# A change to a kernel

A Trainium2 kernel in raw Bass. Each change is traced through the code before it is run; then its result is given, and at the end why.

## The inputs

From the reference program:

~~~python
kernel_name = 'mk_xattn_ffn_d4_seqx_r8_7108c0'
~~~

The reference program's inputs, by name, type and shape:

~~~text
x: float32 [4, 512, 128]
ctx_1024: float32 [4, 77, 128]
mask_BxS2_bk0: bool [4, 77]
L0_xattn_Wq: float32 [128, 1024]
L0_xattn_Wk: float32 [128, 1024]
L0_xattn_Wv: float32 [128, 1024]
L0_xattn_Wo: float32 [1024, 128]
L0_xattn_bo: float32 [128]
L0_ffn_norm_weight: float32 [128]
L0_ffn_gate_weight: bfloat16 [8, 128]
L0_ffn_gate_bias: bfloat16 [8]
L0_ffn_mlp1_weight: bfloat16 [8, 256, 128]
L0_ffn_mlp1_bias: bfloat16 [8, 256]
L0_ffn_mlp2_weight: bfloat16 [8, 128, 128]
L0_ffn_mlp2_bias: bfloat16 [8, 128]
L1_xattn_wq_w: float32 [128, 128]
L1_xattn_wq_b: float32 [128]
L1_xattn_wk_w: float32 [128, 128]
L1_xattn_wk_b: float32 [128]
L1_xattn_wv_w: float32 [128, 128]
L1_xattn_wv_b: float32 [128]
L1_xattn_dense_w: float32 [128, 128]
L1_xattn_dense_b: float32 [128]
L1_ffn_Wr: float32 [128, 8]
L1_ffn_W1: float32 [8, 128, 512]
L1_ffn_W2: float32 [8, 512, 128]
L2_xattn_W: float32 [128, 256]
L2_xattn_b: float32 [128]
L2_ffn_W1: float32 [8, 128, 512]
L2_ffn_b1: float32 [8, 512]
L2_ffn_W2: float32 [8, 512, 128]
L2_ffn_b2: float32 [8, 128]
L3_xattn_W: float32 [128, 128]
L3_xattn_b: float32 [128]
L3_ffn_gate_w: float32 [8, 128]
L3_ffn_w1: float32 [8, 128, 128]
L3_ffn_w2: float32 [8, 128, 128]
L3_ffn_w3: float32 [8, 128, 128]
L3_ffn_w1s: float32 [1, 128, 128]
L3_ffn_w2s: float32 [1, 128, 128]
L3_ffn_w3s: float32 [1, 128, 128]
~~~

## The kernel

This version passes the check below. Parts that the changes do not touch are left out, as marked.

~~~python
import math
import numpy as np
import concourse.bass as bass
from concourse import mybir
from contextlib import ExitStack
F32 = mybir.dt.float32
BF16 = mybir.dt.bfloat16
U8 = mybir.dt.uint8
I32 = mybir.dt.int32
ALU = mybir.AluOpType
ACT = mybir.ActivationFunctionType
AXX = mybir.AxisListType.X
P = 128
B, SEQ, D = 4, 512, 128
G, J = B, SEQ // P
T = G * J
# ... lines 17 to 23 left out
E = 8
# ... lines 25 to 88 left out
def build(nc, A, out):
    ctx = ExitStack()
    with ctx:
# ... lines 92 to 94 left out
        def sem(name):
            stage, _, signal = name.partition("_")
# ... lines 97 to 101 left out
        def at(name, n):
            stage, _, signal = name.partition("_")
            base = 1 if name in FROM_ONE or (stage in STAGES and signal in FROM_ONE) else 0
            for s, count in SIGNALS.get(signal, ()) if stage in STAGES else ():
                if s == stage:
                    return sem(name), n + base
                base += count
            assert stage not in STAGES or signal not in SIGNALS, name
            return sem(name), n + base
# ... lines 111 to 124 left out
        identb = sb("identb", [P, P], BF16)
# ... lines 126 to 215 left out
        onesb = sb("onesb", [P, P], BF16)
# ... lines 217 to 264 left out
        def b4(i):
            return bank[i][:, :].rearrange("p (j n) -> p j n", j=4)
# ... lines 267 to 284 left out
        def _(sp):
# ... lines 286 to 368 left out
        def _(pool):
# ... lines 370 to 375 left out
            c(pool.tensor_copy(identb[:, :], ident[:, :]))
# ... lines 377 to 385 left out
            c(pool.memset(onesb[:, :], 1.0))
            c(pool.affine_select(out=lower[:, :], in_=onesb[:, :], compare_op=ALU.is_gt, fill=0.0,
# ... lines 388 to 409 left out
            def residual_bias(name, bias, g):
                pool.wait_ge(*at(name + "_ln", G))
                pool.tensor_tensor(X4(g), X4(g), boB[:, bias, :].unsqueeze(1).to_broadcast([P, J, D]),
                                   ALU.add).then_inc(sem(name + "_xb"), 1)
            def attention(name, bias):
                def scale(g, j):
                    t = J * g + j
                    pool.wait_ge(*at(name + "_rs", t + 1))
                    pool.tensor_tensor(prb[:, j, :].rearrange("p (h m) -> p h m", h=H),
                                       prb[:, j, :].rearrange("p (h m) -> p h m", h=H),
                                       rs[:, j % 2, :].unsqueeze(2).to_broadcast([P, H, M]),
# ... lines 421 to 466 left out
            def dispatch1(g):
                pool.wait_ge(*at("f1_idx", g + 1))
                for t in range(J * g, J * (g + 1)):
                    pool.indirect_dma_start(out=rows1, out_offset=bass.IndirectOffsetOnAxis(ap=idx[:, t:t + 1], axis=0),
                                            in_=xr[:, t, :], in_offset=None).then_inc(sem("f1_put"), 16)
# ... lines 472 to 483 left out
            pool.tensor_copy(b2first[:, :], b2pair[:, 0, :]).then_inc(sem("b2p"), 1)
            pool.wait_ge(*at("b2p", 1))
            for e in range(E):
                pool.tensor_tensor(b2pair[:, e, :], b2pair[:, e, :], b2pair[:, e + 1, :] if e + 1 < E else b2first[:, :],
                                   ALU.add).then_inc(sem("b2p"), 1)
                pool.wait_ge(*at("b2p", e + 2))
# ... lines 490 to 494 left out
            for g in range(G):
                pool.wait_ge(*at("a2_ln", g + 1))
                pool.tensor_tensor(X4(g), X4(g), rowc[:, g, :].unsqueeze(1).to_broadcast([P, J, D]),
# ... lines 498 to 500 left out
            one_bc = ones1[:, :].to_broadcast([P, F])
# ... lines 502 to 518 left out
        def _(pe):
# ... lines 520 to 528 left out
            def mm(o, l, r, start=True, stop=True):
                return pe.matmul(o, l, r, start=start, stop=stop)
# ... lines 531 to 537 left out
            for a in range(2):
                k = begin(J_WQ + a)
                for c in range(4):
                    i = pe.transpose(b4(k)[:, c, :], wq[:, (4 * a + c) * P:(4 * a + c + 1) * P], ident[:, :])
# ... lines 542 to 554 left out
            for a in range(4):
                i = pe.transpose(b4(k)[:, a, :], w4r[:, a, :], ident[:, :])
# ... lines 557 to 568 left out
            for b in range(B):
                for q in range(4):
                    k = begin(J_VW + 4 * b + q)
                    for a, h in enumerate(HORD[4 * q:4 * q + 4]):
                        o = DH0 * (h % 2)
                        i = mm(b4(k)[0:M, a, :], vT[o:o + DH0, h // 2, b * M:(b + 1) * M], wo[o:o + DH0, h // 2, :])
                    end(i)
            pe.wait_ge(*at("vmask", B + 1))
            for b in range(B + 1):
                k = begin(J_VB + b)
                src = vmask[:, b, :] if b < B else omask
                for q in range(3):
                    i = pe.transpose(b4(k)[0:PW, q, :], src[:, q * PW:(q + 1) * PW], ident[:, :])
# ... lines 582 to 584 left out
            for a in range(3):
                i = pe.transpose(b4(k)[:, a, :], w3r[:, a, :], ident[:, :])
# ... lines 587 to 592 left out
            for a in range(2):
                k = begin(J_M1 + a)
                for c in range(8):
                    n = 8 * a + c
                    i = pe.transpose(bb(k)[:, c, :], m1r[:, n // 2, (n % 2) * P:(n % 2 + 1) * P], identb[:, :])
                end(i)
            k = begin(J_M2)
            for c in range(E):
                i = pe.transpose(bb(k)[:, c, :], m2r[:, c, :], identb[:, :])
            end(i)
            k = begin(J_SMB)
            pe.transpose(bb(k)[:, 0, 0:E], gw0r[:, :], identb[0:E, 0:E])
            for a in range(2):
                i = pe.transpose(bb(k)[:, 0, E * (a + 1):E * (a + 2)], m1br[:, a:2 * P:2], identb[0:E, 0:E])
# ... lines 607 to 610 left out
            for b in range(B):
                i = mm(b4(k)[:, b, :], csB[:, b, :], w3T[:, 1, :])
# ... lines 613 to 617 left out
            def turn(name):
                for g in range(G):
# ... lines 620 to 622 left out
                    for j in range(J):
                        i = pe.transpose(b4(6 + g % 2)[:, j, :], xn[:, J * g + j, :], ident[:, :])
                    i.then_inc(sem(name + "_xt"), 1)
            def attention(name, keys, vals):
# ... lines 627 to 634 left out
                def turned(g, j, first, last=False):
                    t = J * g + j
                    pe.wait_ge(*(at(name + "_last", 1) if last else at(name + "_p", t + 1)))
                    for q in range(3):
                        if not first:
                            pe.wait_ge(*at(name + "_pte", 4 * t - 3 + (q if q < 2 else 3)))
                        for k in range(4 * q, min(4 * q + 4, NK)):
                            i = pe.transpose(b4(3 + q)[0:CH[k], k % 4, :], prb[:, j, k * P:k * P + CH[k]], ident[:, :])
# ... lines 643 to 676 left out
            def narrow_attention():
# ... lines 678 to 712 left out
                def maxima_turned(g):
                    pe.wait_ge(*at("a1_nm", g + 1))
                    for j in range(J):
                        i = pe.transpose(bb(4)[:, j, :], nmb[:, j, :, :].rearrange("p r q -> p (r q)"), identb[:, :])
# ... lines 717 to 733 left out
                def dense(g):
# ... lines 735 to 737 left out
                    for j in range(J):
                        i = mm(b4(6)[:, j, :], attT[:, j * P:(j + 1) * P], w4T[:, 3, :])
# ... lines 740 to 781 left out
            def f1_tokens(g):
# ... lines 783 to 785 left out
                for j in range(J):
                    i = pe.transpose(b4(TURN1[g])[:, j, :], xn[:, J * g + j, :], ident[:, :])
# ... lines 788 to 795 left out
            def f1_ranks(g):
# ... lines 797 to 801 left out
                if g:
                    mm(o, onesb[:, :], ohs[:, g, :].unsqueeze(1).to_broadcast([P, J, E]), False, False)
                for n in range(1, J):
                    i = mm(o[:, n:J, :], onesb[:, :], ohb[:, 0, J * g:J * (g + 1) - n, :], False, n == J - 1)
# ... lines 806 to 808 left out
            for g in range(G):
# ... lines 810 to 812 left out
                for j in range(J):
                    i = pe.transpose(bb(6 + g % 2)[:, j, :], nrm[:, J * g + j, :], identb[:, :])
# ... lines 815 to 821 left out
            def weight_rows(name):
                pe.wait_ge(*at(name + "_cs", 1))
                for a in range(2):
                    for t in range(8):
                        i = pe.transpose(bb(4 + a)[0:C3, t, :], Csp[:, 8 * a + t, :], identb[:, :])
# ... lines 827 to 837 left out
            def f0_down(g, e):
# ... lines 839 to 841 left out
                for j in range(J):
                    i = mm(b4(6)[:, j, :], hid[:, e % 4, j * P:(j + 1) * P], m2T[:, e, :], e == 0 and j == 0,
                           e == E - 1 and j == J - 1)
                i.then_inc(sem("f0_dn"), 1)
                if e == 0:
                    for j in range(J):
                        mm(b4(6)[:, j, :], CT.rearrange("p (t n) -> p t n", t=T)[:, J * g + j, :], m2row[:, :],
# ... lines 849 to 855 left out
                    f0_spread(g, e)
                    if e >= 3:
                        f0_down(g, e - 3)
                    elif not first:
                        f0_down(g - 1, E - 3 + e)
            for g in range(G):
                f0_group(g, g == 0)
            f0_down(G - 1, E - 3)
            f0_down(G - 1, E - 2)
            f0_down(G - 1, E - 1)
            pe.wait_ge(*at("f0_x", G))
            narrow_attention()
            def rank(name):
                pe.wait_ge(*at(name + "_pre", 1))
                o = bank[4][:, 0:T * E]
                mm(o, lower[:, :], ohb[:, 0, :, :].rearrange("p t e -> p (t e)"), True, False)
                mm(o, onesb[:, :], ohb[:, 1, :, :].rearrange("p t e -> p (t e)"), False, True)
                mm(bank[3][:, 0:E], onesb[:, :], ohb[:, 0, T - 1, :], True, False)
                mm(bank[3][:, 0:E], onesb[:, :], ohb[:, 1, T - 1, :], False, True).then_inc(sem(name + "_rk"), 1)
            def turn_rows(name, srt, n):
                for g in range(0, n, 4):
                    pe.wait_ge(*at(f"{name}_xs{g // 4}", 16))
                    if g >= 8:
                        pe.wait_ge(*at(name + "_bte", g // 4 - 1))
                    for k in range(g, min(g + 4, n)):
                        i = pe.transpose(b4(6 + g // 4 % 2)[:, k - g, :], srt[:, k, 0:D], ident[:, :])
                    i.then_inc(sem(name + "_bt"), 1)
            def experts1():
                def up(i, a):
                    pe.wait_ge(*at("f1_w1", 2 * i + a + 1))
                    for q in range(2):
                        if later(i):
                            pe.wait_ge(*at("f1_h", 4 * i + 2 * a + q - 3))
                        for c in range(2):
                            r = mm(bank[2 * a + q][:, c * CAP:(c + 1) * CAP],
                                   wsel1[:, a, (2 * q + c) * P:(2 * q + c + 1) * P],
                                   srtT[:, 0:T * P].rearrange("p (u n) -> p u n", n=CAP)[:, 2 * i + a, :])
                        r.then_inc(sem("f1_up"), 1)
                def down(i, a, last=False):
                    pe.wait_ge(*at("f1_w2", 2 * i + a + 1))
                    pe.wait_ge(*at("f1_h", 4 * i + 2 * a + 2))
                    if later(i):
                        pe.wait_ge(*at("f1_y", 2 * i + a - 1))
                    for r in range(2):
                        for c in range(FC):
                            x = mm(b4(4 + a)[:, r, :], hid1[:, a, c, r * P:(r + 1) * P], wsel2[:, a, c, :],
                                   c == 0, c == FC - 1)
                    x.then_inc(sem("f1_dn"), 1)
                up(0, 0)
                up(0, 1)
                down(0, 0)
                with pe.Fori(1, E // 2) as i:
                    up(i, 0)
                    down(i - 1, 1)
                    up(i, 1)
                    down(i, 0)
                down(E // 2 - 1, 1)
            def experts2():
                def up(k, a):
                    pe.wait_ge(*at("f2_w1", 2 * k + a + 1))
                    if later(k):
                        pe.wait_ge(*at("f2_h", 2 * k + a - 1))
                    for c in range(FC):
                        r = mm(b4(a)[:, c, :], wsel1[:, a, c * P:(c + 1) * P],
                               srtT[:, :].rearrange("p (k n) -> p k n", n=P)[:, k, :])
                    r.then_inc(sem("f2_up"), 1)
                def down(k, a):
                    pe.wait_ge(*at("f2_w2", 2 * k + a + 1))
                    pe.wait_ge(*at("f2_h", 2 * k + a + 1))
                    if later(k):
                        pe.wait_ge(*at("f2_y", 2 * k + a - 1))
                    for c in range(FC):
                        x = mm(bank[4 + a][:, 0:D], hid2[:, a, c, :], wsel2[:, a, c, :], c == 0, c == FC - 1)
                    x.then_inc(sem("f2_dn"), 1)
                up(0, 0)
                up(0, 1)
                down(0, 0)
                with pe.Fori(1, NBLK) as k:
                    up(k, 0)
                    down(k - 1, 1)
# ... lines 936 to 941 stand in the diff
            pe.wait_ge(*at("f1_y", E))
            turn("a2")
            for g in range(G):
                pe.wait_ge(*at("a2_xte", g + 1))
                for j in range(J):
                    i = mm(b4(g)[:, j, :], xnT[:, g, j * P:(j + 1) * P], w3T[:, 0, :])
                i.then_inc(sem("a2_out"), 1)
            pe.wait_ge(*at("a2_x", G))
            rank("f2")
            turn_rows("f2", srt2, NBLK)
            pe.wait_ge(*at("f2_bte", 6))
            experts2()
            pe.wait_ge(*at("f2_y", 2 * NBLK))
            def a3_tokens(g):
                pe.wait_ge(*at("a3_ln", g + 1))
                if g:
                    pe.wait_ge(*at("a3_xte", g))
                for j in range(J):
                    i = pe.transpose(b4(6)[:, j, :], xn[:, J * g + j, :], ident[:, :])
                i.then_inc(sem("a3_xt"), 1)
            def a3_queries(g):
                pe.wait_ge(*at("a3_xte", g + 1))
                if g >= 2:
                    pe.wait_ge(*at("a3_qe", g - 1))
                mm(bank[4 + g % 2][:, :], w3T[:, 2, :], xnT[:, g, :]).then_inc(sem("a3_q"), 1)
            def a3_scores(g):
                pe.wait_ge(*at("a3_qe", g + 1))
                if g >= 2:
                    pe.wait_ge(*at("a3_sub", g - 1))
                for j in range(J):
                    i = mm(bank[2 + g % 2][:, j * M:(j + 1) * M], que2[:, g % 2, j * P:(j + 1) * P],
                           ypT[:, g * M:(g + 1) * M])
                i.then_inc(sem("a3_sc"), 1)
            def a3_turned(g):
                pe.wait_ge(*at("a3_exp", g + 1))
                if g:
                    pe.wait_ge(*at("a3_pte", g))
                for j in range(J):
                    i = pe.transpose(b4(7)[0:M, j, :], p3[:, g, j, :], ident[:, :])
                i.then_inc(sem("a3_pt"), 1)
            def a3_values(g):
                pe.wait_ge(*at("a3_pte", g + 1))
                if g >= 2:
                    pe.wait_ge(*at("a3_av", g - 1))
                for j in range(J):
                    i = mm(b4(g % 2)[:, j, :], prT[0:M, g % 2, j * P:(j + 1) * P], ctxr[:, g, :])
                i.then_inc(sem("a3_out"), 1)
            for s in range(G + 4):
                if s < G:
                    a3_tokens(s)
                if 1 <= s <= G:
                    a3_queries(s - 1)
                if 2 <= s <= G + 1:
                    a3_scores(s - 2)
                if 3 <= s <= G + 2:
                    a3_turned(s - 3)
                if s >= 4:
                    a3_values(s - 4)
            def f3_tokens(g):
                pe.wait_ge(*at("f3_ln", g + 1))
                pe.wait_ge(*(at("f3_xte", g) if g else at("a3_pte", G)))
                for j in range(J):
                    i = pe.transpose(b4(7)[:, j, :], xn[:, J * g + j, :], ident[:, :])
                i.then_inc(sem("f3_xt"), 1)
            def f3_logits(k):
                o = bank[5] if k == 0 else bank[7]
                tiles = range(T)[GATES[k]]
                pe.wait_ge(*at("f3_xte", tiles[-1] // J + 1))
                for n, t in enumerate(tiles):
                    i = mm(o[:, n * E:(n + 1) * E], xnT[:, t // J, (t % J) * P:(t % J + 1) * P], gw3T[:, :])
                i.then_inc(sem("f3_lg"), 1)
            def f3_rows(k):
                pe.wait_ge(*at("f3_cs", min(k, 1) + 1))
                if k:
                    pe.wait_ge(*at("f3_lge", 2))
                    pe.wait_ge(*at("f3_cte", k))
                for n, t in enumerate((range(0, 4), range(4, 12), range(12, 16))[k]):
                    i = pe.transpose(bb(7 if k else 4)[0:C3, n, :], Csp[:, t, :], identb[:, :])
                i.then_inc(sem("f3_ct"), 1)
            def f3_up(n):
# ... lines 1022 to 1032 left out
            def f3_down(n):
# ... lines 1034 to 1037 left out
                for j in range(J):
                    i = mm(b4(6)[:, j, :], hid[:, s, j * P:(j + 1) * P], w2_l3[:, e, :], e in (0, E) and j == 0,
# ... lines 1040 to 1080 left out
        def _(act):
# ... lines 1082 to 1093 left out
            for a in range(2):
                k = ready(J_WQ + a)
                ev(wqT[:, 4 * a:4 * a + 4, :], b4(k))
# ... lines 1097 to 1103 left out
            ev(w4T[:, :, :], b4(k))
# ... lines 1105 to 1114 left out
            for b in range(B):
                for q in range(4):
                    k = ready(J_VW + 4 * b + q)
                    r = HORD[4 * q]
                    ev(vstage[:, b, r:r + 7:2, :], b4(k)[0:M, :, :])
            act.wait_ge(*at("vw_out", 16 * B))
            for b in range(B):
                k = ready(J_VB + b)
                ev(vals1[:, b, :, :], b4(k)[0:PW, 0:3, :])
            k = ready(J_VB + B)
            ev(ones32, b4(k)[0:PW, 0:3, 0:32])
            k = ready(J_W3)
            ev(w3T[:, :, :], b4(k)[:, 0:3, :])
# ... lines 1128 to 1140 left out
            ev(rowc[:, :, :], b4(k), 1.0 / M)
# ... lines 1142 to 1152 left out
            def attention(name):
# ... lines 1154 to 1157 left out
                def evac(g, j, first):
# ... lines 1159 to 1161 left out
                    for q in range(3):
# ... lines 1163 to 1166 left out
                        else:
                            act.activation(prT[:, j % 2, 8 * P:9 * P], b4(5)[:, 0, :], ACT.Copy
                                           ).then_inc(sem(name + "_pte"), 1)
                            act.activation(prT[0:CH[9], j % 2, 9 * P:10 * P], b4(5)[0:CH[9], 1, :], ACT.Copy
# ... lines 1171 to 1238 left out
            def f0_rounded(g):
# ... lines 1240 to 1242 left out
                act.activation(accb[:, :, :], b4(6), ACT.Copy).then_inc(sem("f0_ob"), 1)
# ... lines 1244 to 1276 left out
            def relu2(k, a):
# ... lines 1278 to 1281 left out
                for c in range(FC):
                    i = act.activation(hid2[:, a, c, :], b4(a)[:, c, :], ACT.Relu,
# ... lines 1284 to 1291 left out
            for s in range(G + 4):
# ... lines 1293 to 1312 left out
                if s >= 4:
# ... lines 1314 to 1316 left out
                    for j in range(J):
                        i = act.activation(xn[:, J * g + j, :], b4(g % 2)[:, j, :], ACT.Copy,
# ... lines 1319 to 1353 left out
        def _(dve):
            def bc3(ap, shape, ax):
                return ap.unsqueeze(ax).to_broadcast(shape)
# ... lines 1357 to 1576 left out
            def narrow_attention(following):
# ... lines 1578 to 1598 left out
                def add(g):
                    dve.wait_ge(*at("a1_de", g + 1))
                    dve.wait_ge(*at("a1_xb", g + 1))
                    dve.tensor_tensor(grp(X[:, :, :], g), b4(6), grp(X[:, :, :], g), ALU.add
# ... lines 1603 to 1649 left out
            def f1_placed(g):
# ... lines 1651 to 1659 left out
                dve.tensor_tensor(idx[:, ts], gs[:, 6, ts], tok[:, ts], ALU.add).then_inc(sem("f1_idx"), 1)
# ... lines 1661 to 1689 left out
            dve.tensor_tensor(lg[:, :, :], lg[:, :, :], bc3(gs[:, 0, :], [P, T, E], 2), ALU.subtract
                              ).then_inc(sem("f1_gap"), 1)
# ... lines 1692 to 1704 left out
            def result1(i, a):
                dve.wait_ge(*at("f1_dn", 2 * i + a + 1))
                copy_at(res1.rearrange("p (u r) d -> p u r d", r=2)[:, 2 * i + a, :, :], b4(4 + a)[:, 0:2, :]
# ... lines 1708 to 1721 left out
            for g in range(G):
                dve.wait_ge(*at("a2_out", g + 1))
                dve.wait_ge(*at("a2_xb", g + 1))
                dve.tensor_tensor(grp(X[:, :, :], g), b4(g), grp(X[:, :, :], g), ALU.add).then_inc(sem("a2_x"), 1)
# ... lines 1726 to 1766 left out
            dve.wait_ge(*at("b2p", E + 1))
# ... lines 1768 to 1852 left out
            def f3_sum(n):
# ... lines 1854 to 1858 left out
                dve.tensor_tensor(grp(X[:, :, :], g), b4(6), grp(X[:, :, :], g), ALU.add
# ... lines 1860 to 1941 left out
~~~

## The check

Each version is built for the chip and then run in the instruction-level simulator with its race detector on. The run must end, and the outputs must be finite and agree with the reference within bounds. A version can fail by a data race, a semaphore race, a deadlock, NaN or inf, wrong values, a read of memory that it has not written, or a refusal by the build. The simulator fills memory that was never written with NaN and refuses most reads of bytes that still belong to an earlier tile. The race detector takes semaphore waits and drains, with what follows from them, as order. Queue order serves between TensorE's matmuls and transposes, except in the row-tile case below; on another engine it does not order a compute instruction's write after an earlier compute instruction's read, whatever the distance. It also counts as data races, when nothing orders them, two engines on one PSUM bank and 32-partition quadrant, reads included; two matmuls from different row tiles of one tiling mode into one bank and quadrant; and two Pool instructions in which different Q7 cores both read or both write the same 16 partitions, the cores being counted from each operand's start partition. A wait on an engine's compute instruction covers its earlier compute instructions. Most reads of SBUF or PSUM bytes last written under another tensor's name are refused, padding included.

## Change 1, to the kernel above

~~~diff
--- before.py
+++ after.py
@@ -936,6 +936,10 @@
                     up(k, 1)
                     down(k, 0)
                 down(NBLK - 1, 1)
+            for n in range(4, T + 1):
+                pe.wait_ge(*at("f1_put", 16 * n))
+                for _ in range(4 if n < T else 10):
+                    mm(b4(0)[:, :, :], identb[:, :], onesb[:, :].unsqueeze(1).to_broadcast([P, 4, P]))
             turn_rows("f1", srt1, T)
             pe.wait_ge(*at("f1_bte", 4))
             experts1()
~~~

### Trace

1. The only hunk adds a loop on the TensorE queue, after the helper definitions and before `turn_rows("f1", srt1, T)`. It has 13 trips, n = 4..16 (T = 16), each with `pe.wait_ge(*at("f1_put", 16 * n))`. Four matmuls follow each wait, ten on the last trip. They read `identb` and `onesb` and write all of bank 0 through `b4(0)`. No increment is added, and nothing else is altered.

2. Are the operands legal? `identb` is [P, P] BF16, and the stationary side is 128 x 128. The moving side is `onesb` [P, P] viewed as [P, 4, P] with step 0 in the middle: 512 columns, bf16. `f1_ranks` already uses a broadcast moving operand of this kind. The output is [P, 4, P] fp32, 2048 bytes, exactly one bank. The Trainium skill's PSUM page limits one matmul to 512 fp32 columns in one bank, and this meets it. `start` and `stop` default to True, so each matmul overwrites. No illegal operand appears.

3. Who writes the inputs first? Pool writes `c(pool.tensor_copy(identb[:, :], ident[:, :]))` and `c(pool.memset(onesb[:, :], 1.0))` in the setup. TensorE has already used both: `identb` in the `m1r` transposes and `onesb` in `f1_ranks`. The new reads come later on the same queue, behind those waits. Nothing unwritten is read.

4. Can the junk in bank 0 reach a result? The next printed writer of bank 0 is `up(0, 0)` in `experts1`, `mm(bank[2 * a + q]...)` with start True, on the same queue. TensorE writes land in issue order. Each half of CAP columns starts fresh, and `f1_up` is incremented after it. The junk is overwritten before the `f1_h` reader is released, so values survive.

5. Could another engine still be reading bank 0? The first wait, 64, is aimed at group 0's four scatters, which follow `pool.wait_ge(*at("f1_idx", 1))`. TensorE has by then issued its `f1_ranks` matmuls, yet later groups may still be being evacuated. `TURN1`, the output `o` of `f1_ranks` and the logits' bank stand in lines left out. Whether bank 0 is among them cannot be settled here.

6. What increments `f1_put`? In `dispatch1(g)`: `pool.wait_ge(*at("f1_idx", g + 1))`, then for t in 4g..4g+3 an `indirect_dma_start(...)` with `.then_inc(sem("f1_put"), 16)`. The four DMAs of a group have no wait between them. All groups together give 16 x 16 = 256.

7. Trip n = 5 by hand: the wait is 80. After `f1_idx` reaches 2, DMAs t = 4, 5, 6 and 7 are issued back to back. The sum reaches 80 when any one of them has completed on top of the first four. Does an order make it t = 4? The Trainium skill's DMA page says nothing orders DMAs across the 16 engines, and that with two DMAs in flight on one semaphore the later one's increments can fill the count. So t = 5's increment can meet the wait meant for t = 4.

8. Trip n = 4 by hand: 64 is the sum of group 0. Group 1's scatters wait only for `f1_idx` 2 in the printed lines, with no wait on `f1_put` before them. An increment from t = 4 can stand in for a missing one from t = 0..3. Middle trip n = 10: value 160, with t = 8..11 in flight, is the same case. Last trip n = 16: 256 is the full sum, so only all sixteen increments meet it. This one wait is sound.

9. Does the rest of the kernel take partial sums of concurrent DMAs? `turn_rows` waits for 16 on `f"{name}_xs{g // 4}"`, one semaphore per load, and `vw_out` is awaited at `16 * B`. No printed line waits on a partial sum of this kind, so nothing shown closes the suspicion from steps 7 and 8. That the junk matmuls do not use the scattered rows does not matter: the wait itself is ambiguous.

10. Deadlock? `f1_put` reaches 256 from Pool alone, after `f1_idx`, which depends on TensorE work issued before this point. `turn_rows` needs `f1_xs0`, and the printed lines show no cycle.

11. Weighing: the intermediate waits on `f1_put`, n = 5 first in plainest form, can be met by different unordered DMA increments. A bank 0 conflict is possible but rests on unseen lines. Values would stay right. The forecast is a semaphore race, the remaining doubt being whether the detector takes increments of one Pool DMA queue as ordered.

Verdict before the run: it fails with a semaphore race (chance of passing: 29 in 100).

### Result

The version failed with a semaphore race.

~~~text
SemaphoreRace: PE (I-3137) waits for semaphore $127 put >= 64, which can be met by Pool (I-325) (incremented it to 16), Pool (I-328) (incremented it to 32), Pool (I-331) (incremented it to 48), Pool (I-334) (incremented it to 64) and also by Pool (I-355) (incremented it to 144), Pool (I-358) (incremented it to 160), Pool (I-361) (incremented it to 176), Pool (I-364) (incremented it to 192): on hardware the wait may pass after either.
~~~

## Trying a fix

Steps 7 and 8 found this fault. In the message, PE's wait `put >= 64` is trip n = 4; the totals 16 to 64 are group 0's scatters, and 144 to 192 are group 2's. Group 1's are not named. Pool must order each group after the last, and PE may wait only at group totals.

~~~diff
--- before.py
+++ after.py
@@ -467,4 +467,6 @@
             def dispatch1(g):
                 pool.wait_ge(*at("f1_idx", g + 1))
+                if g:
+                    pool.wait_ge(*at("f1_put", 16 * J * g))
                 for t in range(J * g, J * (g + 1)):
                     pool.indirect_dma_start(out=rows1, out_offset=bass.IndirectOffsetOnAxis(ap=idx[:, t:t + 1], axis=0),
@@ -937,7 +939,7 @@
                     down(k, 0)
                 down(NBLK - 1, 1)
-            for n in range(4, T + 1):
+            for n in range(J, T + 1, J):
                 pe.wait_ge(*at("f1_put", 16 * n))
-                for _ in range(4 if n < T else 10):
+                for _ in range(16 if n < T else 10):
                     mm(b4(0)[:, :, :], identb[:, :], onesb[:, :].unsqueeze(1).to_broadcast([P, 4, P]))
             turn_rows("f1", srt1, T)
~~~

Pool now issues group g only after all 64g earlier counts, so every later increment is ordered after those that PE counts at 64, 128 and 192; 256 is the full sum. The matmul total stays 3 x 16 + 10 = 58. Pool waits only on DMAs it has issued, so no cycle arises. The main risk is bank 0: after 64 a left-out reader of a later group may still use it, a data race that the first message could hide. Chance of passing: 72 in 100.

The patched version passed the check.

The check passes: with both hunks together the semaphore race is gone and no bank 0 conflict was reported, but the patched version was not run on a chip. The patch cures the fault. It gives up the overlap of one group's scatters with the next group's, and nine of the 13 pacing points; the matmul total is kept. "group 2's" assumes that `dispatch1` is called in group order, which stands in left-out lines.

## Why change 1 failed

Where several DMAs raise a semaphore by 16 each, an increment that a wait did not count is safe only if it is ordered after the wait or after the increments that the wait counted. The Trainium skill's DMA page gives the cause on the chip: DMAs in flight on one semaphore can fill each other's count. Before the change, no printed line waited for a partial sum of `f1_put`.

On a chip the wait could really pass early, but the new matmuls read only `identb` and `onesb`, and `up(0, 0)` starts bank 0 afresh, so no scattered row is misread. The harm is to what the wait claims, not to a value (not run).

The trace in hindsight. The forecast was right, and by the true cause. Step 8 decided it: at the wait for 64, a later scatter's increment "can stand in for a missing one from t = 0..3".

The reported wait is that of n = 4, traced in step 8; the message does not name step 11's plainest case, n = 5. Step 8 chose t = 4 as the stand-in, while the message names only the 9th to 12th increments; t = 4 is neither confirmed nor refuted, and why the 5th to 8th are not listed does not follow from the printed lines.

Step 11's doubt whether the detector orders one Pool queue's increments is settled: it does not order those named. Step 5's bank 0 doubt rested on left-out lines. The patched version still starts the same matmul in bank 0 after the wait for 64, and the detector found no conflict there. Step 10 also leans on left-out lines.

To carry over. When a change adds a wait on a semaphore that several DMAs raise by 16 each, check every threshold below the full sum: unless later DMAs are held back until that wait has passed or until its DMAs are complete, their increments can meet it, even if the waiting work reads none of the data.
